# A change to a kernel

A Trainium2 kernel in raw Bass for eight cores. Each change is traced through the code before it is run; then its result is given, and at the end why.

## The inputs

The reference program's inputs, by name, type and shape, before any split over the cores:

~~~text
L0_attn_x: float32 [8, 2048, 2048]
L0_attn_rms_w: float32 [2048]
L0_attn_wq: float32 [2048, 2048]
L0_attn_bq: float32 [2048]
L0_attn_wk: float32 [2048, 2048]
L0_attn_bk: float32 [2048]
L0_attn_wv: float32 [2048, 2048]
L0_attn_bv: float32 [2048]
L0_attn_wo: float32 [2048, 2048]
L0_attn_bo: float32 [2048]
L0_ffn_wq_gate: int32 [5632, 2048]
L0_ffn_s_gate: float32 [5632]
L0_ffn_wq_up: int32 [5632, 2048]
L0_ffn_s_up: float32 [5632]
L0_ffn_wq_down: int32 [2048, 5632]
L0_ffn_s_down: float32 [2048]
~~~

## The kernel

This version passes the check below. Parts that the changes do not touch are left out, as marked.

~~~python
import numpy as np
import ml_dtypes
from contextlib import ExitStack
from types import SimpleNamespace
import concourse.bass as bass
import concourse.mybir as mybir
from concourse.bass_utils import run_bass_kernel_spmd
F32 = mybir.dt.float32
BF16 = mybir.dt.bfloat16
I32 = mybir.dt.int32
AF = mybir.ActivationFunctionType
ALU = mybir.AluOpType
AX = mybir.AxisListType
D, T, HID = 2048, 2048, 5632
NDC, NH, NHC = D // 128, D // 128, HID // 128
TF, QG = 1024, 256
EPS = 1e-5
NEG = -3.0e38
INV_SQRT_HD = 2.0 / np.sqrt(128.0)
UC = 64.0
class CFG:
    def __init__(self):
        self.D, self.T, self.HID = D, T, HID
        self.NDC, self.NH, self.NHC = NDC, NH, NHC
        self.QG = QG
        self.theta = 10000.0
FULL = CFG()
class Tally:
    def __init__(self, nc, es, name, step, book):
        self.sem = es.enter_context(nc.semaphore(name))
        self.step = step
        self.n = 0
        self.known = name in book
        self.when = book.setdefault(name, {})
    def up(self, *keys):
        self.n += self.step
        for k in keys:
            self.when[k] = self.n
        return self.sem, self.step
    def at(self, key):
        return self.sem, self.when[key] if self.known else 1
def build_once(book):
    nc = bass.Bass("TRN2", target_bir_lowering=False)
    c = SimpleNamespace()
    dt = lambda n, s, ty, k="ExternalInput": nc.dram_tensor(n, s, ty, kind=k).ap()
# ... lines 46 to 68 left out
    c.wg_sc = dt("wg_sc", [NHC * 128, NDC * 128], BF16, "Internal")
    c.wu_sc = dt("wu_sc", [NHC * 128, NDC * 128], BF16, "Internal")
    c.wd_sc = dt("wd_sc", [NDC * 128, NHC * 128], BF16, "Internal")
    c.aoD = dt("aoD", [D, T], BF16, "Internal")
    c.out = dt("out", [D, T], F32, "ExternalOutput")
    es = ExitStack()
    with es:
        sb = lambda n, s, ty: es.enter_context(nc.sbuf_tensor(n, s, ty))
        c.ones_bf = sb("ones_bf", [128, 128], BF16)
        c.ones_f = sb("ones_f", [16, 128], F32)
        c.zero_pt = sb("zero_pt", [128, 1], F32)
        c.tri = sb("tri", [128, 2, 128], BF16)
        c.sel = sb("sel", [128, 128], BF16)
        c.id16 = sb("id16", [16, 16], F32)
        c.km = sb("km", [16, 3], F32)
        c.qm = sb("qm", [16, 2], F32)
        c.uu = sb("uu", [16, 2], F32)
        c.dg = sb("dg", [16, 32], F32)
        c.ubs = sb("ubs", [128, 32], F32)
        c.ubp = sb("ubp", [128, 16], F32)
        c.s_bq = sb("s_bq", [128, NH], F32)
        c.s_bk = sb("s_bk", [128, NH], F32)
        c.s_bv = sb("s_bv", [128, NH], F32)
        c.s_bo = sb("s_bo", [128, NDC], F32)
        c.s_gam = sb("s_gam", [128, NDC], F32)
        c.s_sg = sb("s_sg", [128, NHC], F32)
        c.s_su = sb("s_su", [128, NHC], F32)
        c.s_sde = sb("s_sde", [128, NDC], F32)
        tal = lambda n, step=1: Tally(nc, es, n, step, book)
        S = SimpleNamespace()
        S.const_in = tal("const_in", 16)
        S.const_set = tal("const_set")
        S.pe = tal("pe_done")
        S.act = tal("act_done")
        S.dve = tal("dve_done")
        S.xq_in = [tal(f"xq_in{i}", 16) for i in range(NDC)]
        S.xb_in = [tal(f"xb_in{i}", 16) for i in range(2)]
        S.xp_in = [tal(f"xp_in{i}", 16) for i in range(2)]
        S.w_in4 = [[tal(f"w_in4{i}{j}", 16) for j in range(2)] for i in range(4)]
        S.raw_in = [[tal(f"raw_in{i}{j}", 16) for j in range(2)] for i in range(4)]
        S.kept = [[tal(f"kept{i}{j}", 16) for j in range(2)] for i in range(4)]
        S.y_in = [[tal(f"y_in{i}{j}", 16) for j in range(4)] for i in range(2)]
        S.y_out = [[tal(f"y_out{i}{j}", 16) for j in range(4)] for i in range(2)]
        S.pool = tal("pool_done")
        S.X_in = [tal(f"X_in{i}", 16) for i in range(NDC)]
        S.xs_in = [tal(f"xs_in{i}", 16) for i in range(2)]
        S.w_in = [tal(f"w_in{i}", 16) for i in range(4)]
        S.Y_in = [tal(f"Y_in{i}", 16) for i in range(NDC)]
        S.rope_in = [tal(f"rope_in{i}", 16) for i in range(2)]
        S.rq_in = [tal(f"rq_in{i}", 16) for i in range(2)]
        S.ao_out = [tal(f"ao_out{i}", 16) for i in range(2)]
        S.oc_out = [tal(f"oc_out{i}", 16) for i in range(2)]
        for p in range(2):
            with ExitStack() as ph:
                F = alloc_ffn(nc, ph, p)
                block = ph.enter_context(nc.Block())
                src, dst = (c.xT, c.R1) if p == 0 else (c.R2, c.out)
                f = Ffn(c, S, F, p, src, dst)
                block.tensor(f.pe)
                block.scalar(f.act)
                block.vector(f.dve)
                block.gpsimd(f.pool)
                block.sync(f.sp)
            if p == 0:
                with ExitStack() as ph:
                    A = alloc_attn(nc, ph)
                    block = ph.enter_context(nc.Block())
                    a = Attn(c, S, A)
                    block.tensor(a.pe)
                    block.scalar(a.act)
                    block.vector(a.dve)
                    block.gpsimd(a.pool)
                    block.sync(a.sp)
    return nc
def build_nc():
    book = {}
    build_once(book)
    return build_once(book)
NHP = NHC // 2
SLICE = NHP // 2
GW = SLICE * 128
B12, B21, B11, B22 = 0, 1, 2, 3
BANK = (B12, B21, B12, B11, B21, B11, B22)
BLOCKS = ("22", "11", "12", "21")
SUMS = {0: ("11", "12", 1), 3: ("11", "22", 1), 4: ("21", "22", 1), 5: ("12", "22", -1), 6: ("21", "11", -1)}
LAST_SUM = {"22": 5, "11": 6, "12": 5, "21": 6}
class Set:
    def __init__(self, n, ti, kind, sl, i):
        self.n, self.ti, self.kind, self.sl, self.i = n, ti, kind, sl, i
        self.nj = SLICE if kind == "d" else NDC // 2
        self.base = 4 if kind == "u" else 0
def all_sets():
    out = []
    for ti in range(T // TF):
        for sl in range(2):
            for hp in range(sl * SLICE, (sl + 1) * SLICE):
                out.append(Set(len(out), ti, "g", sl, hp))
                out.append(Set(len(out), ti, "u", sl, hp))
            for m in range(NDC // 2):
                out.append(Set(len(out), ti, "d", sl, m))
    return out
SETS = all_sets()
STORE = lambda s: s.i % 2 == 1
PER_TILE = len(SETS) // 2
DOWN = {(s.ti, s.sl, s.i): s.n for s in SETS if s.kind == "d"}
def before_in_bank(s):
    for q in reversed(SETS[:s.n]):
        if q.base == s.base:
            return q
    return None
BEFORE = [before_in_bank(s) for s in SETS]
def alloc_ffn(nc, ph, u):
    F = SimpleNamespace()
    base = nc.sbuf_base
    F.arena = ph.enter_context(nc.sbuf_tensor(f"f{u}_arena", [128, 209664 // 4], F32))
    at = lambda n, s, ty, off: nc.alloc_sbuf_tensor_at(f"f{u}_{n}", s, ty, offset=base + off)
    oX, oG = 0, 57344
    oW = oG + 78848
    oGT = oW + 13 * 2816
    oS = oGT + 16384
    oP = oS + 12288
    F.xf = [at(f"xf{k}", [128, NDC // 2, 512], BF16, oX + k * 8192) for k in range(7)]
    F.gf = [at(f"gf{k}", [128, SLICE, 512], BF16, oG + k * SLICE * 1024) for k in range(7)]
    F.wb = [[at(f"wb{b}{i}", [128, GW], BF16, oW + (j * 2 + i) * 2816) for i in range(2)]
            for j, b in enumerate(BLOCKS)]
    F.ws = {k: at(f"ws{k}", [128, GW], BF16, oW + (8 + j) * 2816) for j, k in enumerate(SUMS)}
    F.gt = [[at(f"gt{i}{b}", [128, 512], F32, oGT + (i * 4 + b) * 2048) for b in range(4)] for i in range(2)]
    F.s5 = at("s5", [128, 512], F32, oS)
    F.v = at("v", [128, 512], F32, oS + 2048)
    F.M = at("M", [128, TF], F32, oS + 4096)
    F.R = at("R", [128, TF], F32, oS + 8192)
    F.xp = [at(f"xp{i}", [128, TF], F32, oP + i * 4096) for i in range(2)]
    F.xb = [at(f"xb{i}", [128, TF], BF16, oP + i * 2048) for i in range(2)]
    F.sq = [at(f"sq{i}", [128, TF], BF16, oP + 4096 + i * 2048) for i in range(2)]
    F.tmp = F.xp[0]
    F.xq = [at(f"xq{i}", [128, TF], F32, oG + i * 4096) for i in range(NDC)]
    F.ps = ph.enter_context(nc.psum_tensor(f"f{u}_ps", [128, 8, 512], F32))
    return F
class Ffn:
    def __init__(self, c, S, F, p, src, dst):
        self.c, self.S, self.F, self.p, self.src, self.dst = c, S, F, p, src, dst
    def raw(self, s):
        return self.p == 0 and (s.ti == 0 or STORE(s))
    def keeps(self, s):
        return self.p == 0 and (s.ti == 1) == STORE(s)
    def granule(self, n, k):
        if k in SUMS:
            return self.F.ws[k][:, 0:SETS[n].nj * 128]
        return self.block(n, ("22", "11")[k - 1])
    def block(self, n, b):
        return self.F.wb[BLOCKS.index(b)][n % 2][:, 0:SETS[n].nj * 128]
    def block_hbm(self, n, b, kept):
        c, s = self.c, SETS[n]
        r, h = 2 * s.i + int(b[0]) - 1, int(b[1]) - 1
        if s.kind == "d":
            t = c.wd_sc if kept else c.wd_t
            o = (s.sl * 2 + h) * GW
        else:
            t = (c.wg_sc if kept else c.wg_t) if s.kind == "g" else (c.wu_sc if kept else c.wu_t)
            o = h * s.nj * 128
        return t[r * 128:(r + 1) * 128, o:o + s.nj * 128]
    def wait_block(self, e, n, b):
        S, p = self.S, self.p
        if n < 2:
            return
        i = BLOCKS.index(b)
        if i < 2:
            e.wait_ge(*S.pe.at(("m", p, n - 2, i + 1)))
        e.wait_ge(*S.dve.at(("sum", p, n - 2, LAST_SUM[b])))
        if self.keeps(SETS[n - 2]):
            e.wait_ge(*S.kept[i][n % 2].at(n - 2))
    def pe(self, e):
        c, S, F, p = self.c, self.S, self.F, self.p
        if p == 0:
            e.wait_ge(*S.const_set.at("ones"))
        for b in (B11, B22):
            for o in range(4):
                e.matmul(F.ps[:, b, o * 128:(o + 1) * 128], c.ones_bf[:], c.ones_bf[:], start=(o == 0), stop=(o == 3))
        for dc in range(NDC):
            self.pe_stats(e, 0, dc)
        for s in SETS:
            self.pe_set(e, s)
    def pe_stats(self, e, ti, dc):
        c, S, F, p = self.c, self.S, self.F, self.p
        if ti and dc == 0:
            u = SETS[DOWN[(0, 0, 0)] - 1].n
            for b in (B12, B21, B11, B22):
                e.wait_ge(*S.dve.at(("y", p, u, b)))
        if ti:
# ... lines 258 to 268 left out
    def pe_set(self, e, s):
        c, S, F, p = self.c, self.S, self.F, self.p
        n, q = s.n, BEFORE[s.n]
        first = s.i == s.sl * SLICE and s.kind != "d"
        for k in range(7):
# ... lines 274 to 284 left out
            if k == 5:
                e.wait_ge(*S.act.at(("v", p, n)))
            if k == 6:
                e.wait_ge(*S.dve.at(("x", p, n)))
            if k in SUMS:
                e.wait_ge(*S.dve.at(("sum", p, n, k)))
            elif self.raw(s):
                e.wait_ge(*S.act.at(("cv", n, BLOCKS[k - 1])))
            else:
                e.wait_ge(*S.w_in4[k - 1][n % 2].at((p, n)))
            w = self.granule(n, k)
            for j in range(s.nj):
                if s.kind == "g" and first and s.sl == 0 and k < 2:
                    e.wait_ge(*(S.dve if k else S.act).at(("xf", p, s.ti, j)))
                if s.kind == "d" and s.i == 0 and k == 0 and j == SLICE - 1:
                    e.wait_ge(*S.act.at(("hf", p, n - 1, 1)))
                if s.kind == "d" and s.i == 0 and k == 1 and j == SLICE - 1:
                    e.wait_ge(*S.dve.at(("hf", p, n - 1)))
                rhs = F.gf[k][:, j, :] if s.kind == "d" else F.xf[k][:, j, :]
                m = e.matmul(F.ps[:, bank, :], w[:, j * 128:(j + 1) * 128], rhs,
                             start=(j == 0 and k < 2), stop=(j == s.nj - 1), skip_group_check=(k > 1))
            m.then_inc(*S.pe.up(("m", p, n, k)))
            if k == 5 and s.kind == "d" and s.sl == 0 and s.ti == 0:
                for dc in (2 * s.i, 2 * s.i + 1):
                    self.pe_stats(e, 1, dc)
    def act(self, e):
        c, S, F, p = self.c, self.S, self.F, self.p
        for dc in range(NDC):
            e.wait_ge(*S.xq_in[dc].at(p))
            if dc >= 2:
                e.wait_ge(*S.pe.at(("st", p, 0, dc - 2)))
            e.activation(F.xb[dc % 2][:], F.xq[dc][:], AF.Copy).then_inc(*S.act.up(("xb", p, dc)))
        self.act_mean(e, 0)
        self.act_rstd(e, 0)
        if p == 0:
            for b in ("11", "12", "22", "21"):
                self.act_convert(e, 0, b)
        for j in range(NDC // 2):
            self.act_cast(e, 0, j, F.xq[j], F.xq[j + 8])
        for s in SETS:
            self.act_set(e, s)
        for h in range(4):
            e.wait_ge(*S.y_out[1][h].at((p, SETS[-1].n)))
            e.wait_ge(*S.y_out[0][h].at((p, SETS[-1].n - 1)))
    def act_mean(self, e, ti):
        c, S, F, p = self.c, self.S, self.F, self.p
        e.wait_ge(*S.pe.at(("st", p, ti, NDC - 1)))
        if ti:
            e.wait_ge(*S.dve.at(("xn", p, 0, NDC // 2 - 1)))
        e.activation(F.M[:], F.ps[:, 4:6, :].rearrange("p a b -> p (a b)"), AF.Copy, scale=1.0 / D).then_inc(
            *S.act.up(("mean", p, ti)))
    def act_rstd(self, e, ti):
        S, F, p = self.S, self.F, self.p
        e.wait_ge(*S.dve.at(("ve", p, ti)))
        e.activation(F.tmp[:], F.tmp[:], AF.Ln).then_inc(*S.act.up(("ln", p, ti)))
        e.wait_ge(*S.act.at(("ln", p, ti)))
        e.activation(F.R[:], F.tmp[:], AF.Exp, scale=-0.5).then_inc(*S.act.up(("rstd", p, ti)))
    def act_cast(self, e, ti, j, lo, hi):
        S, F, p = self.S, self.F, self.p
        e.wait_ge(*S.dve.at(("xn", p, ti, j)))
        e.activation(F.xf[4][:, j, :], lo[:, 0:512], AF.Copy)
        e.activation(F.xf[0][:, j, :], hi[:, 512:1024], AF.Copy).then_inc(*S.act.up(("xf", p, ti, j)))
    def act_convert(self, e, n, b):
        c, S, F, p = self.c, self.S, self.F, self.p
        w = self.block(n, b)
        i = BLOCKS.index(b)
        e.wait_ge(*S.raw_in[i][n % 2].at(n))
        e.activation(w, w, AF.Identity, bias=c.zero_pt[:]).then_inc(*S.act.up(("cv", n, b)))
        if self.keeps(SETS[n]):
            e.wait_ge(*S.act.at(("cv", n, b)))
            e.dma_start(self.block_hbm(n, b, True), w).then_inc(*S.kept[i][n % 2].up(n % PER_TILE, n))
    def act_set(self, e, s):
        c, S, F, p = self.c, self.S, self.F, self.p
        n = s.n
        ps = lambda b: F.ps[:, s.base + b, :]
        ahead = n + 1 if n + 1 < len(SETS) and self.raw(SETS[n + 1]) else None
        gt = F.gt[s.i % 2]
        prev = SETS[n - 1] if n else None
        if prev is not None and prev.kind == "u" and s.kind == "d":
            self.act_hidden(e, prev, 1)
        if n == PER_TILE:
            self.act_cast(e, 1, NDC // 2 - 1, F.xp[0], F.xp[1])
        e.wait_ge(*S.pe.at(("m", p, n, 0)))
        if n:
            e.wait_ge(*S.dve.at(("t", p, n - 1)))
        e.activation(F.s5[:], ps(B12), AF.Copy).then_inc(*S.act.up(("s5", p, n)))
        if prev is not None and prev.kind == "u" and s.kind != "d":
            self.act_hidden(e, prev, 1)
        if s.kind == "d" and s.ti == 0 and s.sl == 1 and s.i:
            self.act_cast(e, 1, s.i - 1, F.xp[0], F.xp[1])
        if prev is not None and prev.kind == "d":
            self.act_out(e, prev, (B11, B22))
        if s.kind == "g":
            self.act_silu(e, s, B12, 2)
        e.wait_ge(*S.pe.at(("m", p, n, 3)))
        if n:
            e.wait_ge(*S.dve.at(("x", p, n - 1)))
        e.activation(F.v[:], ps(B11), AF.Copy).then_inc(*S.act.up(("v", p, n)))
        if s.kind == "d" and s.ti == 0 and s.sl == 0:
            self.act_square(e, 2 * s.i)
            self.act_square(e, 2 * s.i + 1)
        if s.kind == "g" and s.ti == 0 and s.sl == 1 and s.i == SLICE:
            self.act_mean(e, 1)
        if ahead is not None:
            self.act_convert(e, ahead, "11")
        if s.kind == "g":
            self.act_silu(e, s, B21, 4)
        if ahead is not None:
            self.act_convert(e, ahead, "12")
        if s.kind == "g":
            self.act_silu(e, s, B11, 5)
        if ahead is not None:
            self.act_convert(e, ahead, "22")
        if s.kind == "d":
            self.act_out(e, s, (B12, B21))
        if s.kind == "u":
            self.act_hidden(e, s, 0)
        if s.kind == "g":
            self.act_silu(e, s, B22, 6)
        if ahead is not None:
            self.act_convert(e, ahead, "21")
        if s.kind == "u" and s.ti == 0 and s.sl == 1 and s.i == SLICE:
            self.act_rstd(e, 1)
        if n == len(SETS) - 1:
            self.act_out(e, s, (B11, B22))
    def act_square(self, e, dc):
        S, F, p = self.S, self.F, self.p
        e.wait_ge(*S.xb_in[dc % 2].at((p, dc)))
        if dc >= 2:
            e.wait_ge(*S.pe.at(("st", p, 1, dc - 2)))
        e.activation(F.sq[dc % 2][:], F.xb[dc % 2][:], AF.Square).then_inc(*S.act.up(("sq", p, 1, dc)))
    def act_silu(self, e, s, b, k):
        c, S, F, p = self.c, self.S, self.F, self.p
        r = 2 * s.i + (b == B21 or b == B22)
        e.wait_ge(*S.pe.at(("m", p, s.n, k)))
        if b == B21:
            e.wait_ge(*S.dve.at(("x", p, s.n)))
        if b == B12:
            if s.i >= s.sl * SLICE + 2:
                e.wait_ge(*S.dve.at(("hf", p, s.n - 3)))
            elif s.sl or s.ti:
                for h in range(4):
                    e.wait_ge(*S.y_out[0][h].at((p, self.last_down(s, 0))))
                    e.wait_ge(*S.y_out[1][h].at((p, self.last_down(s, 1))))
        e.activation(F.gt[s.i % 2][b][:], F.ps[:, s.base + b, :], AF.Silu, scale=c.s_sg[:, r:r + 1]).then_inc(
            *S.act.up(("y", p, s.n, b)))
    def last_down(self, s, par):
        n = DOWN[(s.ti, 0, 0)] if s.sl else DOWN[(s.ti - 1, 1, 0)]
        return n + 6 + par
    def act_hidden(self, e, s, h):
        S, F, p = self.S, self.F, self.p
        j = s.i % SLICE
        gt = F.gt[s.i % 2]
        e.wait_ge(*S.dve.at(("y", p, s.n, B22 if h else B11)))
        if s.i == s.sl * SLICE and (s.sl or s.ti) and h == 0:
            e.wait_ge(*S.pe.at(("m", p, self.last_down(s, 1), 4)))
        if h:
            e.activation(F.gf[0][:, j, :], gt[B22][:], AF.Copy).then_inc(*S.act.up(("hf", p, s.n, 1)))
        else:
            e.activation(F.gf[4][:, j, :], gt[B11][:], AF.Copy).then_inc(*S.act.up(("hf", p, s.n, 0)))
    def act_out(self, e, s, blocks):
        S, F, p = self.S, self.F, self.p
        for b in blocks:
            r, o = 2 * s.i + (b == B21 or b == B22), s.ti * TF + 512 * (b == B12 or b == B22)
            e.wait_ge(*S.dve.at(("y", p, s.n, b)))
            e.dma_start(self.dst[r * 128:(r + 1) * 128, o:o + 512], F.gt[s.i % 2][b][:]).then_inc(
                *S.y_out[s.i % 2][b].up((p, s.n)))
    def dve(self, e):
        c, S, F, p = self.c, self.S, self.F, self.p
        if p == 0:
            e.wait_ge(*S.const_in.at("last"))
            e.tensor_scalar(c.s_sde[:], c.s_sde[:], 0.5, None, ALU.mult).then_inc(*S.dve.up("sde"))
            e.wait_ge(*S.dve.at("sde"))
        for dc in range(NDC):
            e.wait_ge(*S.xq_in[dc].at(p))
            if dc >= 2:
                e.wait_ge(*S.pe.at(("st", p, 0, dc - 2)))
            e.tensor_mul(F.sq[dc % 2][:], F.xq[dc][:], F.xq[dc][:]).then_inc(*S.dve.up(("sq", p, 0, dc)))
        self.dve_var(e, 0)
        for k in (0, 3, 4, 5, 6):
            self.dve_sum(e, 0, k)
        for j in range(NDC // 2):
            self.dve_normal(e, 0, j, F.xq[j], F.xq[j + 8])
        for s in SETS:
            self.dve_set(e, s)
        self.dve_y(e, SETS[-1], B22, 6)
    def dve_var(self, e, ti):
        c, S, F, p = self.c, self.S, self.F, self.p
        e.wait_ge(*S.act.at(("mean", p, ti)))
        e.tensor_mul(F.tmp[:], F.M[:], F.M[:]).then_inc(*S.dve.up(("mm", p, ti)))
        e.wait_ge(*S.dve.at(("mm", p, ti)))
        e.scalar_tensor_tensor(F.tmp[:], F.ps[:, 6:8, :].rearrange("p a b -> p (a b)"), 1.0 / D, F.tmp[:],
                               ALU.mult, ALU.subtract).then_inc(*S.dve.up(("var", p, ti)))
        e.wait_ge(*S.dve.at(("var", p, ti)))
        e.tensor_scalar(F.tmp[:], F.tmp[:], EPS, None, ALU.add).then_inc(*S.dve.up(("ve", p, ti)))
    def dve_normal(self, e, ti, j, lo, hi):
        S, F, p = self.S, self.F, self.p
        if j == 0:
            e.wait_ge(*S.act.at(("rstd", p, ti)))
        for h, x in enumerate((lo, hi)):
            if ti:
                e.wait_ge(*S.xp_in[h].at((p, j)))
            e.tensor_sub(x[:], x[:], F.M[:]).then_inc(*S.dve.up(("xc%d" % h, p, ti, j)))
        for h, x in enumerate((lo, hi)):
            e.wait_ge(*S.dve.at(("xc%d" % h, p, ti, j)))
            e.tensor_mul(x[:], x[:], F.R[:]).then_inc(*S.dve.up(("xm%d" % h, p, ti, j), ("xn", p, ti, j)))
        e.wait_ge(*S.dve.at(("xn", p, ti, j)))
        r11, r12, r21, r22 = lo[:, 0:512], lo[:, 512:1024], hi[:, 0:512], hi[:, 512:1024]
        self.five_forms(e, F.xf, j, r11, r12, r21, r22).then_inc(*S.dve.up(("xf", p, ti, j)))
    def five_forms(self, e, f, j, r11, r12, r21, r22):
        e.tensor_sub(f[1][:, j, :], r21, r11)
        e.tensor_sub(f[2][:, j, :], r12, r22)
        e.tensor_add(f[3][:, j, :], r11, r22)
        e.tensor_add(f[5][:, j, :], r21, r22)
        return e.tensor_add(f[6][:, j, :], r11, r12)
    def dve_sum(self, e, n, k):
        c, S, F, p = self.c, self.S, self.F, self.p
        x, y, sign = SUMS[k]
        for b in (x, y):
            if self.raw(SETS[n]):
                e.wait_ge(*S.act.at(("cv", n, b)))
            else:
                e.wait_ge(*S.w_in4[BLOCKS.index(b)][n % 2].at((p, n)))
        if n:
            e.wait_ge(*S.pe.at(("m", p, n - 1, k)))
        e.tensor_tensor(self.granule(n, k), self.block(n, x), self.block(n, y),
                        ALU.add if sign > 0 else ALU.subtract).then_inc(*S.dve.up(("sum", p, n, k)))
    def dve_set(self, e, s):
        c, S, F, p = self.c, self.S, self.F, self.p
        n, q = s.n, BEFORE[s.n]
        ps = lambda b: F.ps[:, s.base + b, :]
        prev = SETS[n - 1] if n else None
        nxt = n + 1 if n + 1 < len(SETS) else None
        if prev is not None and prev.kind != "g":
            self.dve_y(e, prev, B22, 6)
        if prev is not None and prev.kind == "u" and s.kind == "d":
            self.dve_hidden(e, prev, 1)
        if n:
            for k in (4, 5, 6):
# ... lines 524 to 526 left out
        if q is not None:
            e.wait_ge(*(S.act if q.kind == "g" else S.dve).at(("y", p, q.n, B11)))
        elif s.kind == "u":
            e.wait_ge(*S.dve.at(("var", p, 0)))
        e.tensor_sub(ps(B11), ps(B21), F.s5[:]).then_inc(*S.dve.up(("t", p, n)))
        if prev is not None and prev.kind == "u" and s.kind != "d":
            self.dve_hidden(e, prev, 1)
        if s.kind != "g":
            self.dve_y(e, s, B12, 2)
        e.wait_ge(*S.act.at(("v", p, n)))
        if s.kind == "g":
            e.wait_ge(*S.act.at(("y", p, n, B12)))
        e.tensor_add(F.v[:], F.v[:], ps(B12)).then_inc(*S.dve.up(("w", p, n)))
        e.wait_ge(*S.dve.at(("w", p, n)))
        e.wait_ge(*S.pe.at(("m", p, n, 4)))
        if q is not None:
            e.wait_ge(*(S.act if q.kind == "g" else S.dve).at(("y", p, q.n, B22)))
        e.tensor_sub(ps(B22), F.v[:], ps(B21)).then_inc(*S.dve.up(("x", p, n)))
        if s.kind != "g":
            self.dve_y(e, s, B21, 4)
            if nxt is not None:
                self.dve_sum(e, nxt, 0)
            self.dve_y(e, s, B11, 5)
            if nxt is not None:
                self.dve_sum(e, nxt, 3)
        elif nxt is not None:
            self.dve_sum(e, nxt, 0)
            self.dve_sum(e, nxt, 3)
        if s.kind == "u":
            self.dve_hidden(e, s, 0)
        if s.kind == "g" and s.ti == 0 and s.sl == 1 and s.i == SLICE:
            self.dve_var(e, 1)
        if s.kind == "d" and s.ti == 0 and s.sl == 1:
            self.dve_normal(e, 1, s.i, F.xp[0], F.xp[1])
    def dve_y(self, e, s, b, k):
        c, S, F, p = self.c, self.S, self.F, self.p
        r = 2 * s.i + (b == B21 or b == B22)
        g = F.gt[s.i % 2][b]
        e.wait_ge(*S.pe.at(("m", p, s.n, k)))
        if s.kind == "u":
            e.wait_ge(*S.act.at(("y", p, s.n - 1, b)))
            e.scalar_tensor_tensor(g[:], F.ps[:, s.base + b, :], c.s_su[:, r:r + 1], g[:],
                                   ALU.mult, ALU.mult).then_inc(*S.dve.up(("y", p, s.n, b)))
        else:
            e.wait_ge(*S.y_in[s.i % 2][b].at((p, s.n)))
            e.scalar_tensor_tensor(g[:], F.ps[:, s.base + b, :], c.s_sde[:, r:r + 1], g[:],
                                   ALU.mult, ALU.add).then_inc(*S.dve.up(("y", p, s.n, b)))
    def dve_hidden(self, e, s, h):
        S, F, p = self.S, self.F, self.p
        j = s.i % SLICE
        gt = F.gt[s.i % 2]
        if h == 0:
            e.wait_ge(*S.dve.at(("y", p, s.n, B11)))
            if s.i == s.sl * SLICE and (s.sl or s.ti):
                e.wait_ge(*S.pe.at(("m", p, self.last_down(s, 1), 6)))
            e.tensor_sub(F.gf[1][:, j, :], gt[B21][:], gt[B11][:])
            e.tensor_add(F.gf[6][:, j, :], gt[B11][:], gt[B12][:]).then_inc(*S.dve.up(("hg", p, s.n)))
        else:
            e.wait_ge(*S.dve.at(("y", p, s.n, B22)))
            e.tensor_sub(F.gf[2][:, j, :], gt[B12][:], gt[B22][:])
            e.tensor_add(F.gf[3][:, j, :], gt[B11][:], gt[B22][:])
            e.tensor_add(F.gf[5][:, j, :], gt[B21][:], gt[B22][:]).then_inc(*S.dve.up(("hf", p, s.n)))
    def pool(self, e):
        c, S, F, p = self.c, self.S, self.F, self.p
        if p == 0:
            e.memset(c.ones_f[:], 1.0)
            e.memset(c.zero_pt[:], -128.0)
            e.memset(c.ones_bf[:], 1.0).then_inc(*S.const_set.up("ones"))
            self.pool_raw(e, 0)
            self.pool_raw(e, 1)
        for s in SETS:
            if s.n + 2 < len(SETS) and self.raw(SETS[s.n + 2]):
                self.pool_raw(e, s.n + 2)
            if s.ti == 0 and s.sl == 0 and s.n >= 2 * SLICE - 1 and s.n < 2 * SLICE + NDC // 2 - 1:
                self.pool_rows(e, s.n - 2 * SLICE + 1)
    def pool_rows(self, e, i):
        S, F, p = self.S, self.F, self.p
        for dc in (2 * i, 2 * i + 1):
            if dc >= 2:
                e.wait_ge(*S.pe.at(("st", p, 1, dc - 2)))
                e.wait_ge(*S.act.at(("sq", p, 1, dc - 2)))
            else:
                e.wait_ge(*S.act.at(("rstd", p, 0)))
                e.wait_ge(*S.dve.at(("xn", p, 0, NDC // 2 - 1)))
            e.dma_start(F.xb[dc % 2][:], self.src[dc * 128:(dc + 1) * 128, TF:2 * TF]).then_inc(
                *S.xb_in[dc % 2].up((p, dc)))
    def pool_raw(self, e, n):
        S, F, p = self.S, self.F, self.p
        for i, b in enumerate(BLOCKS):
            self.wait_block(e, n, b)
            e.dma_start(self.block(n, b), self.block_hbm(n, b, False)).then_inc(*S.raw_in[i][n % 2].up(n))
    def sp(self, e):
        c, S, F, p = self.c, self.S, self.F, self.p
        if p == 0:
            for d, s in ((c.s_bq, c.bq_col), (c.s_bk, c.bk_col), (c.s_bv, c.bv_col), (c.s_bo, c.bo_col),
                         (c.s_gam, c.gam_col), (c.s_sg, c.sg_col), (c.s_su, c.su_col),
                         (c.sel, c.sel_in), (c.id16, c.id_in)):
                e.dma_start(d[:], s).then_inc(*S.const_in.up(d.name))
            e.dma_start(c.tri[:], c.tri_in.rearrange("p (a b) -> p a b", a=2)).then_inc(*S.const_in.up("tri"))
            e.dma_start(c.s_sde[:], c.sd_col).then_inc(*S.const_in.up("last"))
        for dc in range(NDC):
            e.dma_start(F.xq[dc][:], self.src[dc * 128:(dc + 1) * 128, 0:TF]).then_inc(*S.xq_in[dc].up(p))
        for n in range(2):
            if not self.raw(SETS[n]):
                self.sp_weights(e, n)
        for s in SETS:
            if s.kind == "d":
                self.sp_blocks(e, s)
            if s.n + 2 < len(SETS) and not self.raw(SETS[s.n + 2]):
                self.sp_weights(e, s.n + 2)
    def sp_weights(self, e, n):
        S, F, p = self.S, self.F, self.p
        for i, b in enumerate(BLOCKS):
            self.wait_block(e, n, b)
            if n >= PER_TILE or p:
                e.wait_ge(*S.kept[i][n % 2].at(n % PER_TILE))
            e.dma_start(self.block(n, b), self.block_hbm(n, b, True)).then_inc(*S.w_in4[i][n % 2].up((p, n)))
    def sp_blocks(self, e, s):
        S, F, p = self.S, self.F, self.p
        src = self.dst if s.sl else self.src
        for b in (B12, B21, B11, B22):
            r, o = 2 * s.i + (b == B21 or b == B22), s.ti * TF + 512 * (b == B12 or b == B22)
            if s.i >= 2:
                e.wait_ge(*S.y_out[s.i % 2][b].at((p, s.n - 2)))
            elif b == B12:
                e.wait_ge(*S.dve.at(("hf", p, DOWN[(s.ti, s.sl, 0)] - 1)))
                e.wait_ge(*S.act.at(("hf", p, DOWN[(s.ti, s.sl, 0)] - 1, 1)))
            if s.sl:
                e.wait_ge(*S.y_out[s.i % 2][b].at((p, DOWN[(s.ti, 0, s.i)])))
            e.dma_start(F.gt[s.i % 2][b][:], src[r * 128:(r + 1) * 128, o:o + 512]).then_inc(
                *S.y_in[s.i % 2][b].up((p, s.n)))
        if s.ti == 0 and s.sl == 1:
            for h in range(2):
                if s.i:
                    e.wait_ge(*S.dve.at(("xf", p, 1, s.i - 1)))
                    e.wait_ge(*S.act.at(("xf", p, 1, s.i - 1)))
                else:
                    e.wait_ge(*S.act.at(("rstd", p, 1)))
                dc = s.i + 8 * h
                e.dma_start(F.xp[h][:], self.src[dc * 128:(dc + 1) * 128, TF:2 * TF]).then_inc(
                    *S.xp_in[h].up((p, s.i)))
NT = T // TF
NP = NH // 2
NPIECE = 48
LAG = 2
def alloc_attn(nc, ph):
    A = SimpleNamespace()
    base = nc.sbuf_base
    A.arena = ph.enter_context(nc.sbuf_tensor("a_arena", [128, ARENA // 4], F32))
    at = lambda n, s, ty, off: nc.alloc_sbuf_tensor_at("a_" + n, s, ty, offset=base + off)
    oK, oV = 0, 32768
    oQ = oV + 65536
    oX = oQ + 16384
    oW = oX + 32768
    oR = oW + 16384
    oST = oR + 4096
    oS = oST + 18432
    A.K = [at(f"K{i}", [128, T], BF16, oK + i * 4096) for i in range(NP)]
    A.V = [at(f"V{i}", [128, D], BF16, oV + i * 4096) for i in range(NDC)]
    A.Q = [at(f"Q{i}", [128, TF], BF16, oQ + i * 2048) for i in range(NP)]
    A.X = [at(f"X{i}", [128, TF], BF16, oX + i * 2048) for i in range(NDC)]
    A.W = [at(f"W{i}", [128, D], BF16, oW + i * 4096) for i in range(4)]
    A.ce = at("ce", [128, TF], BF16, oR)
    A.se = at("se", [128, TF], BF16, oR + 2048)
    A.xs_tmp = [at(f"xt{i}", [128, TF], BF16, oR + i * 2048) for i in range(2)]
    A.M = [at(f"M{i}", [128, TF], F32, oST + i * 4096) for i in range(NT)]
    A.R1 = [at(f"R{i}", [128, TF], F32, oST + 8192 + i * 4096) for i in range(NT)]
    A.RS = at("RS", [128, TF], BF16, oST + 16384)
    A.kf = [at(f"kf{i}", [128, TF], BF16, oS + i * 2048) for i in range(4)]
    A.rt = [at(f"rt{i}", [128, TF], BF16, oS + 8192 + i * 2048) for i in range(2)]
    A.xs = [at(f"xs{i}", [128, TF], BF16, oS + 12288 + i * 2048) for i in range(2)]
    A.sq = [at(f"sq{i}", [128, TF], BF16, oS + 16384 + i * 2048) for i in range(2)]
# ... lines 699 to 707 left out
    A.ps = ph.enter_context(nc.psum_tensor("a_ps", [128, 8, 512], F32))
    return A
ARENA = 32768 + 65536 + 16384 + 32768 + 16384 + 4096 + 18432 + 21504
class Item:
    def __init__(self, tt, i, g, kc, r, first, last):
        self.tt, self.i, self.g, self.kc, self.first, self.last = tt, i, g, kc, first, last
        self.diag = r is not None
        self.w0 = (r or 0) * 128
def items(tt):
    out = []
    for i in range(NP):
        for g in range(2):
            gq = 2 * tt + g
            order = [(4 * gq + r, r) for r in range(4)] + [(kc, None) for kc in range(4 * gq)]
            for n, (kc, r) in enumerate(order):
                out.append(Item(tt, i, g, kc, r, n == 0, n == len(order) - 1))
    return out
ITEMS = [items(tt) for tt in range(NT)]
PAIR_END = [[n for n, it in enumerate(ITEMS[tt]) if it.last] for tt in range(NT)]
class Attn:
    def __init__(self, c, S, A):
        self.c, self.S, self.A = c, S, A
    def pair_at(self, tt, n):
        return PAIR_END[tt].index(n) if n in PAIR_END[tt] else None
    def pe(self, e):
        c, S, A = self.c, self.S, self.A
        self.n_sq = 0
        self.pe_stats(e, 0, A.X, 0, NDC)
        for tt in range(NT):
            self.pe_kq(e, tt, "k")
            self.pe_kq(e, tt, "q")
            self.pe_v(e, tt)
            self.pe_softmax(e, tt)
        for tt in range(NT):
            self.pe_out(e, tt)
    def pe_stats(self, e, tt, src, lo, hi):
        c, S, A = self.c, self.S, self.A
        for dc in range(lo, hi):
            x = src[dc] if tt == 0 else src[dc % 2]
            e.wait_ge(*(S.X_in[dc].at(0) if tt == 0 else S.xs_in[dc % 2].at(dc)))
            for o in range(2):
# ... lines 749 to 756 left out
    def pe_kq(self, e, tt, which):
        c, S, A = self.c, self.S, self.A
        for i in range(NP):
            for ab in range(2):
                n = tt * NPIECE + (16 if which == "q" else 0) + i * 2 + ab
                if i:
                    e.wait_ge(*S.act.at(("f", tt, which, i - 1, ab)))
                elif which == "q":
                    e.wait_ge(*S.act.at(("f", tt, "k", NP - 1, ab)))
                elif tt:
                    e.wait_ge(*S.act.at(("p", tt - 1, len(ITEMS[tt - 1]) - 1)))
                e.wait_ge(*S.w_in[n % 4].at(n))
# ... lines 769 to 784 left out
    def pe_norm(self, e, tt, which, i, bank):
        c, S, A = self.c, self.S, self.A
        if i == 0 and tt == 0:
            e.wait_ge(*S.dve.at(("rs", 1)))
        if i == 0 and tt:
            e.wait_ge(*S.dve.at(("ao", tt - 1, 2 * NP - 1, 1)))
        e.wait_ge(*S.pool.at(("sq", self.n_sq)))
        for o in range(2):
            m = e.matmul(A.ps[0:16, bank + o, :], c.sel[:, i * 16:(i + 1) * 16],
                         A.sq[self.n_sq % 2][:, o * 512:(o + 1) * 512], start=(i == 0), stop=(i == NP - 1))
        m.then_inc(*S.pe.up(("sq", self.n_sq), (which + "n", tt, i)))
        self.n_sq += 1
    def pe_v(self, e, tt):
        c, S, A = self.c, self.S, self.A
        for cg in range(4):
            for pc in range(4):
                n = tt * NPIECE + 32 + cg * 4 + pc
                e.wait_ge(*S.w_in[n % 4].at(n))
                for tc in range(8):
                    if cg == 0 and pc == 0 and tc == 6:
                        self.pe_norm(e, tt, "q", NP - 1, 6)
                    if pc == 0:
                        if cg:
                            e.wait_ge(*(S.dve if tc % 2 else S.act).at(("v", tt, cg - 1, tc)))
                        elif tc < 4:
                            e.wait_ge(*S.act.at(("f", tt, "q", NP - 1, tc // 2)))
                        else:
# ... lines 812 to 825 left out
        c, S, A = self.c, self.S, self.A
# ... lines 827 to 853 left out
    def pe_values(self, e, tt, n):
        c, S, A = self.c, self.S, self.A
        it = ITEMS[tt][n]
        P = A.P[n % 4]
# ... lines 858 to 860 left out
        if n == 0:
            e.wait_ge(*S.act.at(("v", tt, 3, 6)))
            e.wait_ge(*S.dve.at(("v", tt, 3, 5)))
            e.wait_ge(*S.dve.at(("ubs", tt)))
        elif it.first:
            e.wait_ge(*S.dve.at(("pv", tt, self.pair_at(tt, n - 1), 1)))
        for h in range(2):
# ... lines 868 to 873 left out
    def pe_spread(self, e, tt, p, h):
        c, S, A = self.c, self.S, self.A
        e.wait_ge(*S.dve.at(("li", tt, p)))
        if h:
            e.wait_ge(*S.dve.at(("ao", tt, p, 0)))
        elif p:
            e.wait_ge(*S.dve.at(("ao", tt, p - 1, 1)))
        else:
            e.wait_ge(*S.dve.at(("v", tt, 3, 7)))
        e.matmul(A.ps[:, 7, :], c.ones_bf[h * 64:h * 64 + 1, :], A.li[h * 64:h * 64 + 1, :],
                 start=True, stop=True).then_inc(*S.pe.up(("sp", tt, p, h)))
    def pe_out(self, e, tt):
        c, S, A = self.c, self.S, self.A
        for doc in range(NDC):
            n = NT * NPIECE + tt * NDC + doc
            b = (doc % 2) * 2
            if doc >= 2:
                e.wait_ge(*S.dve.at(("oc", tt, doc - 2)))
            elif tt:
                e.wait_ge(*S.dve.at(("oc", tt - 1, NDC - 2 + doc)))
            else:
# ... lines 895 to 906 left out
    def act(self, e):
        for tt in range(NT):
            if tt == 0:
                self.act_stats(e, 0)
            self.act_kq(e, tt, "k")
            if tt == 0:
                self.act_stats(e, 1)
            self.act_kq(e, tt, "q")
            self.act_v(e, tt)
            self.act_softmax(e, tt)
    def act_stats(self, e, tt):
        c, S, A = self.c, self.S, self.A
# ... lines 919 to 930 left out
    def act_kq(self, e, tt, which):
        c, S, A = self.c, self.S, self.A
# ... lines 933 to 935 left out
        for i in range(NP):
            for ab in range(2):
                e.wait_ge(*S.pe.at((which, tt, i, ab)))
                if i >= 2:
                    e.wait_ge(*S.dve.at((which, tt, i - 2)))
                elif which == "q":
                    e.wait_ge(*S.dve.at(("k", tt, NP - 2 + i)))
                e.activation(A.kf[(i % 2) * 2 + ab][:], A.ps[:, 2 * ab:2 * ab + 2, :].rearrange("p a b -> p (a b)"),
                             AF.Identity, bias=bias[:, ab * 8 + i:ab * 8 + i + 1]).then_inc(
                    *S.act.up(("f", tt, which, i, ab)))
    def act_v(self, e, tt):
        c, S, A = self.c, self.S, self.A
        e.wait_ge(*S.dve.at(("u", tt)))
        e.activation(c.uu[:], c.uu[:], AF.Ln).then_inc(*S.act.up(("uln", tt)))
        e.wait_ge(*S.act.at(("uln", tt)))
        e.activation(c.uu[:], c.uu[:], AF.Exp, scale=0.5).then_inc(*S.act.up(("urt", tt)))
        for cg in range(4):
            for tc in range(0, 8, 2):
                e.wait_ge(*S.pe.at(("v", tt, cg, tc)))
                e.activation(A.V[tt * 8 + tc][:, cg * 512:(cg + 1) * 512], A.ps[:, tc, :], AF.Copy).then_inc(
                    *S.act.up(("v", tt, cg, tc)))
    def act_softmax(self, e, tt):
        c, S, A = self.c, self.S, self.A
        e.wait_ge(*S.dve.at(("ubp", tt)))
        e.wait_ge(*S.dve.at(("q", tt, NP - 1)))
        for n, it in enumerate(ITEMS[tt]):
            e.wait_ge(*S.pe.at(("s", tt, n)))
            if n >= 4:
                e.wait_ge(*S.pe.at(("pv", tt, n - 4)))
            sl = n % 2
            k = it.g * 8 + it.i
            e.activation(A.P[n % 4][:, :, it.w0:512], A.ps[:, 2 * sl:2 * sl + 2, it.w0:512], AF.Exp,
                         scale=INV_SQRT_HD, bias=c.ubp[:, k:k + 1]).then_inc(*S.act.up(("p", tt, n)))
    def dve(self, e):
        S = self.S
        for tt in range(NT):
            if tt == 0:
                self.dve_stats(e, 0)
                self.dve_xn(e, 0)
            self.dve_kq(e, tt, "k")
            if tt == 0:
                self.dve_stats(e, 1)
            self.dve_kq(e, tt, "q")
            self.dve_bound(e, tt)
            self.dve_v(e, tt)
            self.dve_softmax(e, tt)
        for tt in range(NT):
            self.dve_out(e, tt)
    def dve_stats(self, e, tt):
        c, S, A = self.c, self.S, self.A
# ... lines 986 to 1005 left out
    def dve_xn(self, e, tt):
        c, S, A = self.c, self.S, self.A
        e.wait_ge(*S.dve.at(("rs", tt)))
        for dc in range(NDC):
            e.wait_ge(*S.pool.at(("xc", tt, dc)))
            e.scalar_tensor_tensor(A.X[dc][:], A.xs_tmp[dc % 2][:], c.s_gam[:, dc:dc + 1], A.RS[:],
                                   ALU.mult, ALU.mult).then_inc(*S.dve.up(("xn", tt, dc)))
    def dve_kq(self, e, tt, which):
        c, S, A = self.c, self.S, self.A
        if which == "k":
            for k in range(2):
                e.wait_ge(*S.rope_in[k].at(tt))
            if tt:
                e.wait_ge(*S.pool.at(("bv", tt - 1, 2 * NP - 1, 1)))
        elif tt == 0:
            e.wait_ge(*S.dve.at(("rs", 1)))
        for i in range(NP):
            e.wait_ge(*S.act.at(("f", tt, which, i, 0)))
            if i or which == "q":
                e.wait_ge(*S.dve.at((which, tt, i - 1) if i else ("k", tt, NP - 1)))
            e.tensor_mul(A.rt[0][:], A.ce[:], A.kf[(i % 2) * 2][:]).then_inc(*S.dve.up((which + "c", tt, i)))
            e.wait_ge(*S.act.at(("f", tt, which, i, 1)))
            e.tensor_mul(A.rt[1][:], A.se[:], A.kf[(i % 2) * 2 + 1][:]).then_inc(*S.dve.up((which + "s", tt, i)))
            e.wait_ge(*S.dve.at((which + "s", tt, i)))
            dst = A.K[i][:, tt * TF:(tt + 1) * TF] if which == "k" else A.Q[i][:]
            e.tensor_add(dst, A.rt[0][:], A.rt[1][:]).then_inc(*S.dve.up((which, tt, i)))
    def dve_bound(self, e, tt):
        c, S, A = self.c, self.S, self.A
# ... lines 1034 to 1060 left out
        c, S, A = self.c, self.S, self.A
# ... lines 1062 to 1074 left out
        c, S, A = self.c, self.S, self.A
# ... lines 1076 to 1106 left out
    def dve_take(self, e, tt, p):
        c, S, A = self.c, self.S, self.A
        e.wait_ge(*S.pe.at(("pv", tt, PAIR_END[tt][p])))
        if p:
            e.wait_ge(*S.dve.at(("li", tt, p - 1)))
        e.tensor_copy(A.ls[:], A.ps[:, 6, :]).then_inc(*S.dve.up(("ls", tt, p)))
        if p >= 2:
            e.wait_ge(*S.pool.at(("bv", tt, p - 2, 1)))
        for h in range(2):
            e.tensor_copy(A.pv[p % 2][h][:], A.ps[:, 4 + h, :]).then_inc(*S.dve.up(("pv", tt, p, h)))
    def dve_out(self, e, tt):
        c, S, A = self.c, self.S, self.A
        for doc in range(NDC):
# ... lines 1120 to 1122 left out
            if doc >= 2:
                e.wait_ge(*S.oc_out[doc % 2].at((tt, doc - 2)))
            elif tt:
                e.wait_ge(*S.oc_out[doc % 2].at((tt - 1, NDC - 2 + doc)))
            e.scalar_tensor_tensor(A.oc[doc % 2][:], A.ps[:, b:b + 2, :].rearrange("p a b -> p (a b)"),
# ... lines 1128 to 1130 left out
        c, S, A = self.c, self.S, self.A
# ... lines 1132 to 1177 left out
    def pool_x(self, e, tt, dcs):
        c, S, A = self.c, self.S, self.A
        if tt:
            e.wait_ge(*S.pe.at(("v", tt - 1, 3, 7)))
        for dc in dcs:
            e.dma_start(A.X[dc][:], c.R1[dc * 128:(dc + 1) * 128, tt * TF:(tt + 1) * TF]).then_inc(
                *S.X_in[dc].up(tt))
    def pool_piece(self, e, n):
        c, S, A = self.c, self.S, self.A
        if n >= 4:
            e.wait_ge(*S.pe.at(("w", n - 4)))
        if n >= NT * NPIECE:
            m = (n - NT * NPIECE) % NDC
            src = c.wo_t
        else:
            k, m = (n % NPIECE) // 16, (n % NPIECE) % 16
            src = (c.wk_t, c.wq_t, c.wv_t)[k]
            if k < 2:
                m = (m % 2) * 8 + m // 2
        e.dma_start(A.W[n % 4][:], src[m * 128:(m + 1) * 128, :]).then_inc(*S.w_in[n % 4].up(n))
    def pool_square(self, e, src):
        S, A = self.S, self.A
        if self.m_sq >= 2:
            e.wait_ge(*S.pe.at(("sq", self.m_sq - 2)))
        e.tensor_mul(A.sq[self.m_sq % 2][:], src, src).then_inc(*S.pool.up(("sq", self.m_sq)))
        self.m_sq += 1
    def pool_centre(self, e, tt, dc):
        S, A = self.S, self.A
        if dc >= 2:
            e.wait_ge(*S.dve.at(("xn", tt, dc - 2)))
        e.tensor_sub(A.xs_tmp[dc % 2][:], A.X[dc][:], A.M[tt][:]).then_inc(*S.pool.up(("xc", tt, dc)))
    def pool_softmax(self, e, tt):
        c, S, A = self.c, self.S, self.A
        for dc in range(2 * NP + 2):
# ... lines 1212 to 1218 left out
            for h in range(2 if p >= 0 else 0):
                k = 2 * p + h
                hd = 2 * (p // 2) + h
                if k >= 2:
                    e.wait_ge(*S.ao_out[h].at((tt, k - 2)))
                elif tt:
                    e.wait_ge(*S.ao_out[h].at((tt - 1, 4 * NP - 2 + k)))
                e.wait_ge(*S.dve.at(("ao", tt, p, h)))
# ... lines 1227 to 1229 left out
        c, S, A = self.c, self.S, self.A
# ... lines 1231 to 1245 left out
    def sp(self, e):
        c, S, A = self.c, self.S, self.A
        for tt in range(NT):
            if tt == 0:
                e.wait_ge(*S.dve.at(("xn", 0, NDC - 1)))
            else:
                e.wait_ge(*S.dve.at(("xn", tt, NDC - 1)))
            for k, (buf, src) in enumerate(((A.ce, c.ce_t), (A.se, c.se_t))):
                e.dma_start(buf[:], src[:, tt * TF:(tt + 1) * TF]).then_inc(*S.rope_in[k].up(tt))
            if tt:
                e.wait_ge(*S.pe.at(("v", tt, 3, 7)))
# ... lines 1257 to 1267 left out
        for tt in range(NT):
            for doc in range(NDC):
                if doc >= 2:
                    e.wait_ge(*S.dve.at(("oc", tt, doc - 2)))
                elif tt:
                    e.wait_ge(*S.dve.at(("oc", tt - 1, NDC - 2 + doc)))
                else:
# ... lines 1275 to 1289 left out
    def sp_keep(self, e, tt, doc):
        c, S, A = self.c, self.S, self.A
        e.wait_ge(*S.dve.at(("oc", tt, doc)))
        e.dma_start(c.R2[doc * 128:(doc + 1) * 128, tt * TF:(tt + 1) * TF], A.oc[doc % 2][:]).then_inc(
            *S.oc_out[doc % 2].up((tt, doc)))
def prep_inputs(cfg, x_core, rms_w, wq, bq, wk, bk, wv, bv, wo, bo,
                wg, sg, wu, su, wd, sd):
    D, T, HID = cfg.D, cfg.T, cfg.HID
    NDC, NH, NHC = cfg.NDC, cfg.NH, cfg.NHC
# ... lines 1299 to 1301 left out
    def tile_in_out(w):
        nin, nout = w.shape[0] // 128, w.shape[1] // 128
        return np.ascontiguousarray(
            w.reshape(nin, 128, nout, 128).transpose(2, 1, 0, 3).reshape(nout * 128, nin * 128))
    def tile_quant(w):
        nout, nin = w.shape[0] // 128, w.shape[1] // 128
        return np.ascontiguousarray(
            w.reshape(nout, 128, nin, 128).transpose(0, 3, 2, 1).reshape(nout * 128, nin * 128))
    def tile_down(w):
        return np.ascontiguousarray(
            w.reshape(16, 128, 2, 11, 2, 128).transpose(0, 5, 2, 4, 3, 1).reshape(16 * 128, HID))
# ... lines 1313 to 1329 left out
    def tile_v(w):
        return np.ascontiguousarray(
            w.reshape(4, 4, 128, 4, 512).transpose(3, 0, 2, 1, 4).reshape(4 * 4 * 128, 4 * 512))
# ... lines 1333 to 1375 left out
~~~

## The check

Each version is built for the chip and then run in the instruction-level simulator with its race detector on. The run must end, and the outputs must be finite and agree with the reference within bounds. A version can fail by a data race, a semaphore race, a deadlock, NaN or inf, wrong values, a read of memory that it has not written, or a refusal by the build. The simulator fills memory that was never written with NaN and refuses most reads of bytes that still belong to an earlier tile.

## Change 1, to the kernel above

~~~diff
--- before.py
+++ after.py
@@ -107,8 +107,8 @@
         S.w_in4 = [[tal(f"w_in4{i}{j}", 16) for j in range(2)] for i in range(4)]
         S.raw_in = [[tal(f"raw_in{i}{j}", 16) for j in range(2)] for i in range(4)]
         S.kept = [[tal(f"kept{i}{j}", 16) for j in range(2)] for i in range(4)]
-        S.y_in = [[tal(f"y_in{i}{j}", 16) for j in range(4)] for i in range(2)]
-        S.y_out = [[tal(f"y_out{i}{j}", 16) for j in range(4)] for i in range(2)]
+        S.y_in = [[tal(f"y_in{i}{j}", 16) for j in range(2)] for i in range(2)]
+        S.y_out = [[tal(f"y_out{i}{j}", 16) for j in range(2)] for i in range(2)]
         S.pool = tal("pool_done")
         S.X_in = [tal(f"X_in{i}", 16) for i in range(NDC)]
         S.xs_in = [tal(f"xs_in{i}", 16) for i in range(2)]
@@ -192,7 +192,8 @@
     F.wb = [[at(f"wb{b}{i}", [128, GW], BF16, oW + (j * 2 + i) * 2816) for i in range(2)]
             for j, b in enumerate(BLOCKS)]
     F.ws = {k: at(f"ws{k}", [128, GW], BF16, oW + (8 + j) * 2816) for j, k in enumerate(SUMS)}
-    F.gt = [[at(f"gt{i}{b}", [128, 512], F32, oGT + (i * 4 + b) * 2048) for b in range(4)] for i in range(2)]
+    F.rows = [[at(f"rows{i}{h}", [128, 1024], F32, oGT + (i * 2 + h) * 4096) for h in range(2)] for i in range(2)]
+    F.gt = [[F.rows[i][h][:, o:o + 512] for h, o in ((0, 512), (1, 0), (0, 0), (1, 512))] for i in range(2)]
     F.s5 = at("s5", [128, 512], F32, oS)
     F.v = at("v", [128, 512], F32, oS + 2048)
     F.M = at("M", [128, TF], F32, oS + 4096)
@@ -323,7 +324,7 @@
             self.act_cast(e, 0, j, F.xq[j], F.xq[j + 8])
         for s in SETS:
             self.act_set(e, s)
-        for h in range(4):
+        for h in range(2):
             e.wait_ge(*S.y_out[1][h].at((p, SETS[-1].n)))
             e.wait_ge(*S.y_out[0][h].at((p, SETS[-1].n - 1)))
     def act_mean(self, e, ti):
@@ -373,7 +374,7 @@
         if s.kind == "d" and s.ti == 0 and s.sl == 1 and s.i:
             self.act_cast(e, 1, s.i - 1, F.xp[0], F.xp[1])
         if prev is not None and prev.kind == "d":
-            self.act_out(e, prev, (B11, B22))
+            self.act_out(e, prev, 1)
         if s.kind == "g":
             self.act_silu(e, s, B12, 2)
         e.wait_ge(*S.pe.at(("m", p, n, 3)))
@@ -396,7 +397,7 @@
         if ahead is not None:
             self.act_convert(e, ahead, "22")
         if s.kind == "d":
-            self.act_out(e, s, (B12, B21))
+            self.act_out(e, s, 0)
         if s.kind == "u":
             self.act_hidden(e, s, 0)
         if s.kind == "g":
@@ -406,7 +407,7 @@
         if s.kind == "u" and s.ti == 0 and s.sl == 1 and s.i == SLICE:
             self.act_rstd(e, 1)
         if n == len(SETS) - 1:
-            self.act_out(e, s, (B11, B22))
+            self.act_out(e, s, 1)
     def act_square(self, e, dc):
         S, F, p = self.S, self.F, self.p
         e.wait_ge(*S.xb_in[dc % 2].at((p, dc)))
@@ -423,7 +424,7 @@
             if s.i >= s.sl * SLICE + 2:
                 e.wait_ge(*S.dve.at(("hf", p, s.n - 3)))
             elif s.sl or s.ti:
-                for h in range(4):
+                for h in range(2):
                     e.wait_ge(*S.y_out[0][h].at((p, self.last_down(s, 0))))
                     e.wait_ge(*S.y_out[1][h].at((p, self.last_down(s, 1))))
         e.activation(F.gt[s.i % 2][b][:], F.ps[:, s.base + b, :], AF.Silu, scale=c.s_sg[:, r:r + 1]).then_inc(
@@ -442,13 +443,12 @@
             e.activation(F.gf[0][:, j, :], gt[B22][:], AF.Copy).then_inc(*S.act.up(("hf", p, s.n, 1)))
         else:
             e.activation(F.gf[4][:, j, :], gt[B11][:], AF.Copy).then_inc(*S.act.up(("hf", p, s.n, 0)))
-    def act_out(self, e, s, blocks):
+    def act_out(self, e, s, h):
         S, F, p = self.S, self.F, self.p
-        for b in blocks:
-            r, o = 2 * s.i + (b == B21 or b == B22), s.ti * TF + 512 * (b == B12 or b == B22)
-            e.wait_ge(*S.dve.at(("y", p, s.n, b)))
-            e.dma_start(self.dst[r * 128:(r + 1) * 128, o:o + 512], F.gt[s.i % 2][b][:]).then_inc(
-                *S.y_out[s.i % 2][b].up((p, s.n)))
+        r = 2 * s.i + h
+        e.wait_ge(*S.dve.at(("y", p, s.n, B22 if h else B11)))
+        e.dma_start(self.dst[r * 128:(r + 1) * 128, s.ti * TF:(s.ti + 1) * TF], F.rows[s.i % 2][h][:]).then_inc(
+            *S.y_out[s.i % 2][h].up((p, s.n)))
     def dve(self, e):
         c, S, F, p = self.c, self.S, self.F, self.p
         if p == 0:
@@ -568,7 +568,7 @@
             e.scalar_tensor_tensor(g[:], F.ps[:, s.base + b, :], c.s_su[:, r:r + 1], g[:],
                                    ALU.mult, ALU.mult).then_inc(*S.dve.up(("y", p, s.n, b)))
         else:
-            e.wait_ge(*S.y_in[s.i % 2][b].at((p, s.n)))
+            e.wait_ge(*S.y_in[s.i % 2][b == B21 or b == B22].at((p, s.n)))
             e.scalar_tensor_tensor(g[:], F.ps[:, s.base + b, :], c.s_sde[:, r:r + 1], g[:],
                                    ALU.mult, ALU.add).then_inc(*S.dve.up(("y", p, s.n, b)))
     def dve_hidden(self, e, s, h):
@@ -644,17 +644,17 @@
     def sp_blocks(self, e, s):
         S, F, p = self.S, self.F, self.p
         src = self.dst if s.sl else self.src
-        for b in (B12, B21, B11, B22):
-            r, o = 2 * s.i + (b == B21 or b == B22), s.ti * TF + 512 * (b == B12 or b == B22)
+        for h in range(2):
+            r = 2 * s.i + h
             if s.i >= 2:
-                e.wait_ge(*S.y_out[s.i % 2][b].at((p, s.n - 2)))
-            elif b == B12:
+                e.wait_ge(*S.y_out[s.i % 2][h].at((p, s.n - 2)))
+            elif h == 0:
                 e.wait_ge(*S.dve.at(("hf", p, DOWN[(s.ti, s.sl, 0)] - 1)))
                 e.wait_ge(*S.act.at(("hf", p, DOWN[(s.ti, s.sl, 0)] - 1, 1)))
             if s.sl:
-                e.wait_ge(*S.y_out[s.i % 2][b].at((p, DOWN[(s.ti, 0, s.i)])))
-            e.dma_start(F.gt[s.i % 2][b][:], src[r * 128:(r + 1) * 128, o:o + 512]).then_inc(
-                *S.y_in[s.i % 2][b].up((p, s.n)))
+                e.wait_ge(*S.y_out[s.i % 2][h].at((p, DOWN[(s.ti, 0, s.i)])))
+            e.dma_start(F.rows[s.i % 2][h][:], src[r * 128:(r + 1) * 128, s.ti * TF:(s.ti + 1) * TF]).then_inc(
+                *S.y_in[s.i % 2][h].up((p, s.n)))
         if s.ti == 0 and s.sl == 1:
             for h in range(2):
                 if s.i:
~~~

### Trace

**1. Hunks in order.**
- `S.y_in`, `S.y_out`: four semaphores per parity become two, indexed by row half h.
- `F.rows[i][h]`, [128, 1024] F32 at `oGT + (i*2+h)*4096`. `F.gt[i][b]` becomes a 512-column slice of it.
- End of `act`: waits over h in range(2).
- `act_set`: three `act_out` calls take h in place of a block pair. The mid-set call was (B12, B21) and is now half 0.
- `act_silu`: `y_out` waits over two halves.
- `act_out`: one [128, 1024] store, waiting on y of B11 (h=0) or B22 (h=1).
- `dve_y`: `y_in` index `b == B21 or b == B22`.
- `sp_blocks`: two [128, 1024] loads replace four.

**2. Do the slices name the right bytes?** B12, B21, B11, B22 = 0, 1, 2, 3. The tuple list gives B12 → (0, 512), B21 → (1, 0), B11 → (0, 0), B22 → (1, 512). The old code used `r = 2*s.i + (b == B21 or b == B22)` and column offset `512*(b == B12 or b == B22)`. These are the same places: B12 row 2i right, B21 row 2i+1 left, B11 row 2i left, B22 row 2i+1 right. Rows take 4 × 4096 = 16384 bytes, exactly oS − oGT, so nothing overlaps `s5`. The values agree.

**3. Is the slice usable where a tensor stood?** Uses are `F.gt[..][b][:]` and `gt[B22][:]`, now indexing an access pattern. `granule` already returns a pattern which `pe_set` slices again with `w[:, j*128:(j+1)*128]`, so patterns take an index. Engine operands are [128, 512] F32 in SBUF with unit step and a start at 0 or 2048 bytes into the row, so element alignment holds. The DMAs are F32 [128, 1024], between DRAM and SBUF, without transpose. Legal as seen.

**4. Does a store see both halves of its row?** In `dve_set` for a d set the order is y B12, y B21, `dve_sum(nxt, 0)`, y B11, `dve_sum(nxt, 3)`; y B22 comes at the next `dve_set`, or at the end of `dve`. Each carries `then_inc` on the cumulative `S.dve`. The wait for B11's value needs B12's and B21's increments also. Half 0 (B12, B11) is complete at B11; half 1 (B21, B22) at B22. The engine-attached increments report completion, so this does not rest on mere issue order. Closed.

**5. Can the later wait in the mid-set `act_out` deadlock?** Scalar now stops in `act_set(n)` until y B11 of n, where it stopped at y B21. What lies between on Vector is `dve_sum(nxt, 0)`, then PE's k=5.
- `SUMS[0]` reads "11" and "12" of n+1. If n+1 is raw, the converts "11" and "12" stand earlier in the same `act_set` than `act_out(e, s, 0)`. Their raw loads come from the Pool queue, whose `wait_block(n+1)` needs products and sums of n−1 and possibly kept stores issued in `act_set(n-2)`.
- If n+1 is not raw, `sp_weights(n+1)` runs at SP's iteration n−1. Its `xp` loads for ti=0, sl=1 need the cast of s.i−2, which is in `act_set(n-1)`.
- PE k=5 waits on `("v", p, n)`, already issued by Scalar above, and on sum 5 of n from blocks "12" and "22", converted in `act_set(n-1)`. Convert "21" of n+1, which follows `act_out`, is needed, among the sums, by 4 and 6 of n+1 only.
- PE's `pe_stats(e, 1, dc)` follows k=5's increment, and the squares it needs are before `act_out` in Scalar's stream.

Lines 274 to 284 of `pe_set`, 258 to 268 of `pe_stats` and 524 to 526 are left out; nothing printed gives them a need for a store. No cycle among printed waits.

**6. Can the loads deadlock against stores?** First trip, s.i=0: SP waits on the hidden forms `hf` of the preceding u set; no store of the present slice is involved. Middle, s.i=4 at n: `y_out[0][h]` of n−2. Half 0 is issued in `act_set(n-2)`, half 1 in `act_set(n-1)` just after its s5 copy. Both precede Scalar's stop in `act_set(n)`. Last, s.i=7: the same with parity 1. Closed by `act_out(e, prev, 1)`.

**7. Does a load overwrite bytes in use?** For s.i ≥ 2, load h waits for the store of that very half two sets back, so both blocks are read out. For s.i = 0, 1 only h=0 waits, on Vector's and Scalar's `hf` of the last u set; SP is sequential, so the h=1 load is issued after those waits too. `hf` on Vector follows every hidden form, and Scalar's `hf, 1` follows its `hf, 0`. For sl=1 the wait on `DOWN[(s.ti, 0, s.i)]` covers both column halves of the DRAM row now read, since that store wrote the same row half and 1024 columns.

**8. Could gate activations overwrite a pending store?** At a new slice, s.i with fewer than two predecessors waits on `y_out[0][h]` and `y_out[1][h]`, h=0, 1, at `last_down`: base n+6 and n+7, the d sets with i=6 and i=7. Parities are 0 and 1. All four halves are covered, and the half-1 store of i=7 is issued earlier in the same first g set. Holds.

**9. Do increments on one semaphore overlap?** `y_in[0][0]`: load n, then load n+2, each +16. Load n+2 waits on `y_out[0][0]` of n, whose store waited on y B11 of n, after both B12 and B11 had passed `y_in`. So n+2's increment cannot fill n's wait. The Trainium skill's DMA page warns that two DMAs in flight on one semaphore can let a wait pass early; that is excluded here. For `y_in[.][1]` the same with B22. For `y_out`: store n+2 comes after load n+2, thus after n's full count. Across slices the silu waits of step 8 separate them. Python's True indexes element 1. Closed.

**10. End of phase.** `for h in range(2)` waits on parity 1 at the last n (i=7) and parity 0 at n−1 (i=6). The last half-1 store is issued in the final `act_set` at `n == len(SETS) - 1`. R1 is therefore complete before attention reads it. No surviving `range(4)` over `y_out` is printed.

**11. Weighing.** No fault found. The riskiest new access is the full-row store of half 0, which reads B12 and B11 together; `e.wait_ge(*S.dve.at(("y", p, s.n, B22 if h else B11)))` closes it, and step 5 finds the later stop free of a cycle. What remains is the unseen lines and acceptance of `[:]` on a slice. The forecast is a pass.

Verdict before the run: it passes the check (chance of passing: 94 in 100).

### Result

The version passed the check. It also gave the right result on a Trainium2 chip.

## Why change 1 passed

A near version read memory that it had not written, or went out of bounds:

~~~text
RuntimeError: Attempt to read data for sbuf tensor f0_gt00_70 (id: 54) accessed memory that's potentially conflicting with
  - f0_rows00_78 (line 184, 
~~~

From that version to this one:

~~~diff
--- before.py
+++ after.py
@@ -193,7 +193,6 @@
             for j, b in enumerate(BLOCKS)]
     F.ws = {k: at(f"ws{k}", [128, GW], BF16, oW + (8 + j) * 2816) for j, k in enumerate(SUMS)}
-    F.gt = [[at(f"gt{i}{b}", [128, 512], F32, oGT + (i * 4 + (1, 2, 0, 3)[b]) * 2048) for b in range(4)]
-            for i in range(2)]
     F.rows = [[at(f"rows{i}{h}", [128, 1024], F32, oGT + (i * 2 + h) * 4096) for h in range(2)] for i in range(2)]
+    F.gt = [[F.rows[i][h][:, o:o + 512] for h, o in ((0, 512), (1, 0), (0, 0), (1, 512))] for i in range(2)]
     F.s5 = at("s5", [128, 512], F32, oS)
     F.v = at("v", [128, 512], F32, oS + 2048)
~~~

The easiest place to break was the change of shape under two kinds of access. Loads and stores now move `F.rows[i][h]` whole, while the activations and Vector instructions still work on `F.gt[i][b]`. One line joins them: `F.gt = [[F.rows[i][h][:, o:o + 512] for h, o in ((0, 512), (1, 0), (0, 0), (1, 512))] ...`. Every block is a view of the tensor that the load writes.

The near version placed separate `gt` tensors at the same addresses. `(1, 2, 0, 3)[b]` puts `gt00` at byte 2048, the right half of `rows00`. The bytes and waits were the same. The message names a read of `f0_gt00` conflicting with `f0_rows00`. The read is likely `dve_y` of the first down set, after its load; the printed part of the message names no instruction.

The deciding rule comes from the check and the message: most reads under one tensor's name of bytes last written under another's are refused. It is a checker rule; no chip run of the near version is shown.

Ordering holds separately. A store waits for B11 or B22, the later block of its half in Vector's order. From s.i = 2 on, a load waits for the store of the same half two sets back; the first two of a slice wait for the hidden forms `hf`, and in the second slice every load also waits for the first slice's store of the same row.

The trace in hindsight. Step 4 decides the ordering of the stores, steps 6 and 7 that of the loads, and step 9 the semaphore counts. Recounted: 4 × 4096 = 16384 bytes equals oS − oGT, and the four slices match the old row and column offsets.

Step 1 records that `F.gt` becomes a slice of `F.rows`, and step 2 checks its bytes. No step asks under which name the load writes what `dve_y` reads, the one point where the near version failed. Step 5 rests partly on left-out lines. The run settles that doubt, and step 11's about `[:]` on a slice.

To carry over. When separate DMA buffers are merged into a wider one that compute still addresses in parts, check that the parts are slices of the wide tensor, not further tensors allocated at the same addresses. Then check that each wide store waits for the last part written.
